# A change to a kernel

A Trainium2 kernel in raw Bass. Each change is traced through the code before it is run; then its result is given, and at the end why.

## The inputs

From the reference program:

~~~python
kernel_name = 'mk_rec_standalone_d1_rec_r8_17aa39'
~~~

The reference program's inputs, by name, type and shape:

~~~text
r_seq: int32 [512, 200]
L0_rec_emb_table: float32 [12500, 128]
L0_rec_s_w: float32 [128, 512]
L0_rec_s_b: float32 [512]
~~~

## The kernel

This version passes the check below. Parts that the changes do not touch are left out, as marked.

~~~python
from contextlib import ExitStack
import concourse.bass as bass
from concourse import mybir
F32 = mybir.dt.float32
F16 = mybir.dt.float16
BF16 = mybir.dt.bfloat16
I32 = mybir.dt.int32
ALU = mybir.AluOpType
ACT = mybir.ActivationFunctionType
AX = mybir.AxisListType.X
P = 128
STEPS = 3
def capsule_routing(nc, r_seq, table, s_w, s_b, out):
    BATCH, SEQ = r_seq.shape
    ITEMS, D = table.shape
    K = s_w.shape[1] // D
    assert D == P and BATCH % P == 0 and s_b.shape[0] == K * D
    CHUNKS = BATCH // P
    SLOTS = 64
    HALVES = P // SLOTS
    TILES = P // HALVES
    PAIRS = TILES * HALVES
    COLS = PAIRS * K
    BLOCK = 8
    BLOCKS = TILES // BLOCK
    FILL = 4
    GONE = -30000.0
    EPS = 1e-12
    TINY = 1e-30
    GROUP = FILL * P
    GROUPS = -(-ITEMS // GROUP)
    STAGES = 8
    UNIT = 500
    UNITS = ITEMS // UNIT
    assert UNITS * UNIT == ITEMS
    STORE = 1
    STORES = UNITS // STORE
    RING = 3
    SLOTS_OUT = 4
    PARTS = 2
    PEAKS = 5
    COEF_SCALE = 256
    SCALES = 5
    assert SEQ * COEF_SCALE < 65504
    GAPS = [{}] + [{("proj", 0): 1, ("logits", 0): 7, ("norm", 1): 8, ("proj", 1): 1}] * (CHUNKS - 2) + [
        {("proj", 0): 1, ("logits", 0): 7, ("norm", 1): 8, ("proj", 1): 1, ("logits", 1): 8, ("norm", 2): 8}]
    FILLS = {("logits", 1): 5, ("norm", 2): 4}
    EARLY = 2
    LATE = {1: 2, 4: 3}
    SPLITS = 2
    assert len(GAPS) == CHUNKS and STORES * STORE == UNITS
    assert all(sum(sum(g.values()) for g in GAPS[:c + 1]) <= c * UNITS for c in range(CHUNKS))
    def group_parts(g):
        return min(GROUP, ITEMS - g * GROUP) // FILL
    assert all(group_parts(g) * FILL == min(GROUP, ITEMS - g * GROUP) for g in range(GROUPS))
    fills = [("table", g) for g in range(GROUPS)]
    fills += [("items", c, q) for c in range(CHUNKS) for q in range(TILES // FILL)]
    fill_at = {f: n for n, f in enumerate(fills)}
    reader = ["dve" if f[0] == "items" and f[1] == 0 and f[2] % 2 == 1 else "act" for f in fills]
    def reads(engine, n):
        return reader[:n + 1].count(engine)
    ctx = ExitStack()
    with ctx:
        def sb(name, shape, dt=F32):
            return ctx.enter_context(nc.sbuf_tensor(name, shape, dt))
        def bank(name, banks=1):
            return ctx.enter_context(nc.psum_tensor(name, [P, banks * 512], F32))
        def sem(name):
            return ctx.enter_context(nc.semaphore(name))
        tableT = sb("tableT", [P, ITEMS])
        ring = sb("ring", [P, RING, BLOCK * D])
        split = sb("split", [P, 2, TILES, PARTS, D], F16)
        first_rows = split[:, 1, :, :, :].rearrange("p t i d -> p (t i d)").bitcast(F32)
        splitT = sb("splitT", [P, TILES, PARTS, P], F16)
        outst = sb("outst", [P, SLOTS_OUT, STORE * UNIT])
        stage = splitT[:, :, :, :].rearrange("p t i d -> p (t i d)").bitcast(F32)
# ... lines 77 to 84 left out
        scale_row = sb("scale_row", [1, SCALES + 2], I32)
        scale = sb("scale", [P, SCALES])
        row_scale, sums_scale, proj_scale, logits_scale, proj_unscale = (scale[:, i:i + 1] for i in range(SCALES))
        row0 = sb("row0", [P, 1])
        masked_u = sb("masked_u", [1, K * D])
        ident = sb("ident", [P, P])
        ones = sb("ones", [P, P])
        tiny = sb("tiny", [P, 1])
        seq = sb("seq", [P, CHUNKS, SEQ], I32)
        scratch = outst[:, :, :].rearrange("p m n -> p (m n)")
# ... lines 95 to 101 left out
        flag = sb("flag", [1, 1], I32)
        index = sb("index", [P, CHUNKS, TILES], I32)
        weight = sb("weight", [P, CHUNKS, TILES, HALVES])
        weight_kb = sb("weight_kb", [P, CHUNKS, PAIRS], BF16)
        masked_k = sb("masked_k", [1, CHUNKS, PAIRS])
        newest_index = sb("newest_index", [P, CHUNKS], I32)
        newest = sb("newest", [P, D])
        newestT = sb("newestT", [P, P])
        sums = sb("sums", [P, COLS])
        squares = sb("squares", [P, COLS])
        bias_row = squares[0:1, :]
        coef = sb("coef", [P, COLS])
        parts = sb("parts", [P, PARTS, COLS], F16)
        caps = sb("caps", [P, COLS])
        caps_sum = sb("caps_sum", [P, COLS])
        length = squares
        expd = squares
        bias_logits = squares
        match_exp = sb("match_exp", [P, COLS])
        factor = sb("factor", [P, COLS])
        shifted = factor
        peak = sb("peak", [P, PAIRS])
        total = sb("total", [P, PAIRS])
        ratio = sb("ratio", [P, PAIRS])
        final = [sb(f"final{c}", [P, P]) for c in range(CHUNKS)]
        trans = [bank("trans0"), bank("trans1")]
        score = [bank("score0"), bank("score1")]
        acc = bank("acc", 2)
        caps_ps = bank("caps_ps")
        norm = bank("norm")
        lists = norm
        seq_in = sem("seq_in")
        params_in = sem("params_in")
        table_in = [sem(f"table_in{i}") for i in range(STAGES)]
        first_gathered = [sem(f"first_gathered{i}") for i in range(BLOCKS)]
        ring_gathered = [sem(f"ring_gathered{i}") for i in range(RING)]
        ident16_ready = sem("ident16_ready")
# ... lines 139 to 154 left out
        bias_ps_ready = sem("bias_ps_ready")
        masked_ps_ready = sem("masked_ps_ready")
        setup_out = sem("setup_out")
        slots_ready = sem("slots_ready")
        slotsT_ready = sem("slotsT_ready")
        index_ready = sem("index_ready")
        newest_index_ready = sem("newest_index_ready")
        weight_ready = sem("weight_ready")
        trans_full = sem("trans_full")
        trans_read = {"act": sem("trans_read_act"), "dve": sem("trans_read_dve")}
        newestT_ps_ready = sem("newestT_ps_ready")
        acc_ready = sem("acc_ready")
        sums_ready = sem("sums_ready")
        caps_ps_ready = sem("caps_ps_ready")
        caps_read = sem("caps_read")
        even_ready = sem("even_ready")
        bias_logits_ps_ready = sem("bias_logits_ps_ready")
        bias_logits_ready = sem("bias_logits_ready")
        squares_ready = sem("squares_ready")
        norm_ready = sem("norm_ready")
        ln_ready = sem("ln_ready")
        length_ready = sem("length_ready")
        caps_ready = sem("caps_ready")
        proj_ps_ready = sem("proj_ps_ready")
        proj_ready = sem("proj_ready")
        logits_ready = sem("logits_ready")
        shifted_ready = sem("shifted_ready")
        expd_ready = sem("expd_ready")
        coef_ready = sem("coef_ready")
        match_in_ready = sem("match_in_ready")
        match_ready = sem("match_ready")
# ... lines 186 to 195 left out
        HALF = 2
        REST = SEQ - P
# ... lines 198 to 208 left out
        g_exponent = shifted[:, 0:HALF * K].rearrange("p (i k) -> p i k", k=K)
        g_logits = caps_ps[:, 8:8 + HALF * K].rearrange("p (i k) -> p i k", k=K)
        g_listed = sem("g_listed")
        g_listed_ps = sem("g_listed_ps")
# ... lines 213 to 242 left out
        G_STEPS = 31
        def wanted(engine):
            engine.wait_ge(flag_ready, 1)
            return engine.If(engine.value_load(flag[0:1, 0:1], min_val=0, max_val=1) != 0)
        def main_path_over(engine):
            for i in range(SLOTS_OUT):
                engine.wait_ge(stored[i], 16 * (CHUNKS * STORES // SLOTS_OUT))
        def by_k(t, k):
            return t.rearrange("p (n k) -> p n k", k=K)[:, :, k]
        def each_k(t):
            return t.rearrange("p (n k) -> p n k", k=K)
        def over_k(t):
            return t.unsqueeze(2).to_broadcast([P, PAIRS, K])
        HK = HALVES * K
        acc_parts = acc[:, :].rearrange("p (t i c) -> p t i c", i=2, c=HK)
        acc_sides = acc[:, :].rearrange("p (t i c) -> p t c i", i=2, c=HK)
        def by_tile(t):
            return t.rearrange("p (t c) -> p t c", c=HK)
        def gathered(b):
            if b < BLOCKS:
                place, done, uses = first_rows[:, b * BLOCK * D:(b + 1) * BLOCK * D], first_gathered[b], 1
            else:
                uses, slot = divmod(b - BLOCKS, RING)
                place, done, uses = ring[:, slot, :], ring_gathered[slot], uses + 1
            return place.rearrange("p (t d) -> p t d", d=D), done, 16 * BLOCK * uses
        def block_part(b, part):
            c, blk = divmod(b, BLOCKS)
            return split[:, c % 2, blk * BLOCK:(blk + 1) * BLOCK, part, :]
        assert SPLITS * 2 * (STEPS - 1) == BLOCKS and sum(FILLS.values()) <= TILES // FILL
        assert BLOCK // FILL == 2
        block = ctx.enter_context(nc.Block())
        @block.sync
        def _(sp):
            sp.dma_start(seq[:, :, :], r_seq.rearrange("(c p) s -> p c s", p=P)).then_inc(seq_in, 16)
            sp.dma_start(w[:, :], s_w).then_inc(params_in, 16)
            sp.dma_start(bias_row, s_b.unsqueeze(0)).then_inc(params_in, 16)
            sp.dma_start(bias_col[:, :], s_b.rearrange("(k e) -> e k", k=K),
                         allow_slow_non_contiguous=True).then_inc(params_in, 16)
            sp.dma_start(row0[:, :], table[0:1, :].rearrange("o d -> d o"),
                         allow_slow_non_contiguous=True).then_inc(params_in, 16)
            for g in range(GROUPS):
                parts, s = group_parts(g), g % STAGES
                if g >= STAGES:
                    sp.wait_ge(trans_full, fill_at[("table", g - STAGES)] + 1)
                sp.dma_start(stage[0:parts, s * GROUP:(s + 1) * GROUP],
                             table[g * GROUP:g * GROUP + parts * FILL, :].rearrange("(p j) d -> p (j d)", j=FILL)
                             ).then_inc(table_in[s], 16)
            for m in range(CHUNKS * STORES):
# ... lines 291 to 304 left out
        def _(pool):
            nc.gpsimd.memset(ident[:, :], 0.0).then_inc(zeroed, 1)
            nc.gpsimd.memset(weight[:, :, :, :], 0.0).then_inc(zeroed, 1)
            pool.wait_ge(zeroed, 1)
            nc.gpsimd.affine_select(out=ident[:, :], in_=ident[:, :], compare_op=ALU.not_equal, fill=1.0, base=0,
                                    pattern=[[-1, P]], channel_multiplier=1).then_inc(ident_ready, 1)
            pool.wait_ge(ident_ready, 1)
            nc.gpsimd.tensor_copy(ident16[:, :], ident[:, :]).then_inc(ident16_ready, 1)
            pool.wait_ge(params_in, 64)
            nc.gpsimd.tensor_copy(bias_rep[:, :, :], bias_col[:, :].unsqueeze(2).to_broadcast([P, K, P])
# ... lines 315 to 346 left out
        def _(act):
            def fill_out(n):
                act.wait_ge(trans_full, n + 1)
                f = fills[n]
                src = trans[n % 2]
                if f[0] == "table":
                    m = FILL * group_parts(f[1])
                    nc.scalar.copy(tableT[:, f[1] * GROUP:f[1] * GROUP + m].rearrange("d (p j) -> d j p", j=FILL),
                                   src[:, 0:m].rearrange("d (j p) -> d j p", j=FILL)).then_inc(trans_read["act"], 1)
                else:
                    nc.scalar.copy(splitT[:, f[2] * FILL:(f[2] + 1) * FILL, :, :].rearrange("p t i s -> p (t i s)"),
                                   src[:, :].bitcast(F16)).then_inc(trans_read["act"], 1)
            def score_out(u):
                j, m = u % UNITS, u // STORE
                act.wait_ge(score_ready, u + 1)
                if j % STORE == 0 and m >= SLOTS_OUT:
                    act.wait_ge(stored[m % SLOTS_OUT], 16 * (m // SLOTS_OUT))
                nc.scalar.copy(outst[:, m % SLOTS_OUT, (j % STORE) * UNIT:(j % STORE + 1) * UNIT],
                               score[u % 2][:, 0:UNIT]).then_inc(score_read, 1)
            def exp_match(c):
                act.wait_ge(match_shifted, c + 1)
                nc.scalar.activation(match_exp[:, :], shifted[:, :], ACT.Exp).then_inc(match_expd, 1)
            act.add_instruction(mybir.InstLoadActFuncSet(name=nc.get_next_instruction_name(), act_func_set_id=6))
            act.wait_ge(wT_ps_ready, 1)
            nc.scalar.copy(wT[:, :], score[0][:, :]).then_inc(setup_out, 1)
            act.wait_ge(bias_ps_ready, 1)
            nc.scalar.activation(bias_all[:, :], score[1][:, :], ACT.Copy, scale=1.0 / COEF_SCALE).then_inc(setup_out, 1)
            act.wait_ge(masked_ps_ready, 1)
            nc.scalar.copy(masked_u[:, :], norm[0:1, :]).then_inc(setup_out, 1)
            for g in range(GROUPS):
                fill_out(g)
            act.wait_ge(scale_ready, 1)
            def high(b):
                place, done, count = gathered(b)
                act.wait_ge(done, count)
                if b >= BLOCKS and b < 2 * BLOCKS:
                    act.wait_ge(low_ready, b - BLOCKS + 1)
                if b >= 2 * BLOCKS and b % BLOCKS == 0:
                    act.wait_ge(acc_ready, STEPS * (b // BLOCKS - 1))
                nc.scalar.activation(block_part(b, 0), place, ACT.Copy, scale=row_scale).then_inc(high_ready, 1)
            for b in range(BLOCKS):
                high(b)
                if b >= 1:
                    fill_out(fill_at[("items", 0, 2 * (b - 1))])
            fill_out(fill_at[("items", 0, 2 * (BLOCKS - 1))])
            unit = iter(range(CHUNKS * UNITS))
            for c in range(CHUNKS):
                next_block = iter(range((c + 1) * BLOCKS, (c + 2) * BLOCKS))
                next_fill = iter(range(TILES // FILL))
                def splits_ahead():
                    if c + 1 < CHUNKS:
                        for _ in range(SPLITS):
                            high(next(next_block))
                def in_wait(wait):
                    for _ in range(FILLS.get(wait, 0) if c + 1 < CHUNKS else 0):
                        fill_out(fill_at[("items", c + 1, next(next_fill))])
                    if c >= 1 and wait == ("norm", 0):
                        for q in range(sum(FILLS.values()), TILES // FILL):
                            fill_out(fill_at[("items", c, q)])
                    for _ in range(GAPS[c].get(wait, 0)):
                        score_out(next(unit))
                for i in range(STEPS):
                    v = c * STEPS + i
                    if i == 0:
                        act.wait_ge(acc_ready, v + 1)
                        nc.scalar.copy(sums[:, 0:PAIRS], acc[:, 0:PAIRS]).then_inc(sums_ready, 1)
                        if c >= 1:
                            exp_match(c - 1)
                    else:
                        splits_ahead()
                    act.wait_ge(caps_ps_ready, v + 1)
                    nc.scalar.activation(squares[:, :], caps_ps[:, :], ACT.Square).then_inc(squares_ready, 1)
                    act.wait_ge(norm_ready, v + 1)
                    nc.scalar.activation(length[:, :], norm[:, :], ACT.Ln, bias=tiny[:, 0:1]).then_inc(ln_ready, 1)
                    act.wait_ge(ln_ready, v + 1)
                    nc.scalar.activation(length[:, :], length[:, :], ACT.Exp, scale=0.5).then_inc(length_ready, 1)
                    in_wait(("norm", i))
                    if i < STEPS - 1:
                        v = c * (STEPS - 1) + i
                        act.wait_ge(proj_ps_ready, v + 1)
                        nc.scalar.copy(parts[:, 0, :], acc[:, 0:COLS]).then_inc(proj_copied, 1)
                        act.wait_ge(bias_logits_ps_ready, v + 1)
                        nc.scalar.copy(bias_logits[:, :], caps_ps[:, :]).then_inc(bias_logits_ready, 1)
                        splits_ahead()
                        in_wait(("proj", i))
                        act.wait_ge(shifted_ready, v + 1)
                        nc.scalar.activation(expd[:, :], shifted[:, :], ACT.Exp).then_inc(expd_ready, 1)
                        in_wait(("logits", i))
            exp_match(CHUNKS - 1)
            for u in unit:
                score_out(u)
            with wanted(act):
                main_path_over(act)
                with act.Fori(0, BATCH) as n:
                    act.wait_ge(g_trans_ready, n + 1)
                    nc.scalar.copy(g_rowsT, trans[0][:, 0:HALF * P]).then_inc(g_rowsT_ready, 1)
                    for i in range(STEPS):
                        act.wait_ge(g_acc_ready, n * STEPS + (i + 1))
                        nc.scalar.copy(sums[:, 0:K], acc[:, 0:K]).then_inc(g_sums_ready, 1)
                        act.wait_ge(g_caps_ps_ready, n * STEPS + (i + 1))
                        nc.scalar.activation(squares[:, 0:K], caps_ps[:, 0:K], ACT.Square).then_inc(g_squares_ready, 1)
                        act.wait_ge(g_norm_ready, n * STEPS + (i + 1))
                        nc.scalar.activation(length[:, 0:K], norm[:, 0:K], ACT.Ln, bias=tiny[:, 0:1]
                                             ).then_inc(g_ln_ready, 1)
                        act.wait_ge(g_ln_ready, n * STEPS + (i + 1))
                        nc.scalar.activation(length[:, 0:K], length[:, 0:K], ACT.Exp, scale=0.5
                                             ).then_inc(g_length_ready, 1)
                        if i < STEPS - 1:
                            act.wait_ge(g_proj_ps_ready, n * (STEPS - 1) + (i + 1))
                            nc.scalar.copy(g_proj, acc[:, 8:8 + K]).then_inc(g_proj_ready, 1)
                            act.wait_ge(g_shifted_ready, n * (STEPS - 1) + (i + 1))
                            nc.scalar.activation(g_exp, g_exponent, ACT.Exp).then_inc(g_expd_ready, 1)
                    act.wait_ge(g_match_shifted, n + 1)
                    nc.scalar.activation(expd[:, 0:K], shifted[:, 0:K], ACT.Exp).then_inc(g_match_expd, 1)
                for u in range(CHUNKS * UNITS):
                    m = u // STORE
                    act.wait_ge(g_score_ready, u + 1)
                    if u % STORE == 0 and m >= SLOTS_OUT:
                        act.wait_ge(g_stored[m % SLOTS_OUT], 16 * (m // SLOTS_OUT))
                    nc.scalar.copy(outst[:, m % SLOTS_OUT, (u % STORE) * UNIT:(u % STORE + 1) * UNIT],
                                   score[u % 2][:, 0:UNIT]).then_inc(g_score_read, 1)
        @block.vector
        def _(dve):
            steps = [0]
            def then(ins):
                steps[0] += 1
                ins.then_inc(dve_done, 1)
                dve.wait_ge(dve_done, steps[0])
            def prepare(c):
                then(nc.vector.tensor_copy(raw, seq[:, c, :]))
                nc.vector.tensor_single_scalar(is_masked, raw, 0.0, ALU.is_equal)
                then(nc.vector.tensor_scalar(keys, raw, 0.0, float(ITEMS), ALU.is_lt, ALU.mult))
                then(nc.vector.tensor_tensor(eff, raw, keys, ALU.add))
                then(nc.vector.tensor_scalar(eff, eff, 0.0, float(ITEMS - 1), ALU.max, ALU.min))
                then(nc.vector.tensor_single_scalar(is_last, eff, float(ITEMS - 1), ALU.is_equal))
                nc.vector.tensor_copy(newest_index[:, c:c + 1], eff[:, SEQ - 1:SEQ]).then_inc(newest_index_ready, 1)
                nc.vector.reduce_sum(counts[:, 0:1], is_masked, axis=AX)
                then(nc.vector.reduce_sum(counts[:, 1:2], is_last, axis=AX))
                then(nc.vector.tensor_tensor(is_last, is_last, is_masked, ALU.add))
                then(nc.vector.scalar_tensor_tensor(keys, is_last, GONE, eff, ALU.mult, ALU.add))
                for r in range(SLOTS // 8):
                    eight = top[:, 1 + 8 * r:9 + 8 * r]
# ... lines 489 to 501 left out
                for h in range(HALVES):
                    here = slice(h * SLOTS, (h + 1) * SLOTS)
                    last = nc.vector.tensor_copy(index[here, c, :], lists[here, h * TILES:(h + 1) * TILES])
                last.then_inc(index_ready, 1)
                for h in range(HALVES):
                    here = slice(h * SLOTS, (h + 1) * SLOTS)
                    last = nc.vector.tensor_scalar_mul(weight[here, c, :, h],
                                                       lists[here, P + h * TILES:P + (h + 1) * TILES],
                                                       float(COEF_SCALE))
                then(last)
                nc.vector.tensor_scalar_mul(weight_kb[:, c, :], weight[:, c, :, :].rearrange("p t h -> p (t h)"), 1.0 / K)
                nc.vector.tensor_scalar_mul(masked_k[0:1, c, :].rearrange("p (t h) -> p h t", h=HALVES),
                                            lists[0:1, 2 * P:3 * P].rearrange("p (h t) -> p h t", h=HALVES),
                                            1.0 / K).then_inc(weight_ready, 1)
            def squash(dst, v):
                dve.wait_ge(ln_ready, v + 1)
                then(nc.vector.tensor_scalar_add(factor[:, :], norm[:, :], 1.0))
                dve.wait_ge(length_ready, v + 1)
                then(nc.vector.scalar_tensor_tensor(factor[:, :], length[:, :], EPS, factor[:, :], ALU.add, ALU.mult))
                then(nc.vector.reciprocal(factor[:, :], factor[:, :]))
                then(nc.vector.tensor_tensor(factor[:, :], norm[:, :], factor[:, :], ALU.mult))
                return nc.vector.tensor_tensor(dst[:, :], caps_ps[:, :], factor[:, :], ALU.mult)
            def shift(src):
                then(nc.vector.reduce_max(peak[:, :], each_k(src), axis=AX))
                return nc.vector.tensor_tensor(each_k(shifted[:, :]), each_k(src), over_k(peak[:, :]), ALU.subtract)
            def table_peak_of(m):
                size = ITEMS // PEAKS
                last_group = min(GROUPS - 1, ((m + 1) * size - 1) // GROUP)
                dve.wait_ge(trans_read["act"], reads("act", fill_at[("table", last_group)]))
                return nc.vector.tensor_reduce(out=table_peak[:, m:m + 1], in_=tableT[:, m * size:(m + 1) * size],
                                               axis=AX, op=ALU.max, apply_absolute_value=True)
            nc.vector.memset(tiny[:, :], TINY)
            nc.vector.memset(ones[:, :], 1.0).then_inc(ones_ready, 1)
            dve.wait_ge(seq_in, 16)
            for c in range(EARLY):
                prepare(c)
            for m in range(PEAKS):
# ... lines 539 to 541 left out
            dve.wait_ge(params_in, 64)
            nc.vector.tensor_reduce(out=peaks[:, 1:2], in_=w[:, :], axis=AX, op=ALU.max, apply_absolute_value=True
                                    ).then_inc(table_peak_ready, 1)
            dve.wait_ge(table_peak_ps_ready, 1)
            t_bits, w_bits = scale_row[0:1, SCALES:SCALES + 1], scale_row[0:1, SCALES + 1:SCALES + 2]
            both = scale_row[0:1, SCALES:SCALES + 2]
            then(nc.vector.reduce_max(both.bitcast(F32), caps_ps[0:1, 0:2 * P].rearrange("p (x n) -> p x n", x=2),
                                      axis=AX))
            then(nc.vector.tensor_single_scalar(both, both, 23, ALU.logical_shift_right))
            nc.vector.tensor_scalar_max(t_bits, t_bits, 64.0)
            then(nc.vector.tensor_scalar_max(w_bits, w_bits, 88.0))
            nc.vector.tensor_scalar(scale_row[0:1, 0:1], t_bits, -1.0, 268.0, ALU.mult, ALU.add)
            nc.vector.tensor_scalar_add(scale_row[0:1, 1:2], t_bits, -22.0)
            nc.vector.tensor_scalar(scale_row[0:1, 2:3], w_bits, -1.0, 264.0, ALU.mult, ALU.add)
            nc.vector.scalar_tensor_tensor(scale_row[0:1, 3:4], t_bits, -151.0, w_bits, ALU.add, ALU.add)
            then(nc.vector.tensor_scalar_add(scale_row[0:1, 4:5], w_bits, -10.0))
            nc.vector.tensor_single_scalar(scale_row[0:1, 0:SCALES], scale_row[0:1, 0:SCALES], 23,
                                           ALU.logical_shift_left).then_inc(scale_row_ready, 1)
            dve.wait_ge(scale_ps_ready, 1)
            nc.vector.tensor_copy(scale[:, :], caps_ps[:, 2 * P:2 * P + SCALES]).then_inc(scale_ready, 1)
            dve.wait_ge(scale_ready, 1)
            dve.wait_ge(setup_out, 3)
            nc.vector.tensor_scalar(w[:, :], w[:, :], sums_scale, None, ALU.mult)
            nc.vector.tensor_scalar(wT[:, :], wT[:, :], proj_scale, None, ALU.mult).then_inc(w_scaled, 1)
            def attend(c):
                dve.wait_ge(match_ready, c + 1)
                shift(norm[:, :]).then_inc(match_shifted, 1)
                dve.wait_ge(match_expd, c + 1)
                nc.vector.reduce_sum(total[:, :], each_k(match_exp[:, :]), axis=AX)
                then(nc.vector.tensor_tensor(factor[:, :], match_exp[:, :], caps[:, :], ALU.mult))
                nc.vector.reciprocal(ratio[:, :], total[:, :])
                then(nc.vector.reduce_sum(peak[:, :], each_k(factor[:, :]), axis=AX))
                nc.vector.tensor_tensor(final[c][:, :].rearrange("e (h t) -> e h t", h=HALVES),
                                        peak[:, :].rearrange("e (t h) -> e h t", h=HALVES),
                                        ratio[:, :].rearrange("e (t h) -> e h t", h=HALVES), ALU.mult
                                        ).then_inc(final_ready, 1)
            def fill_out(n):
                q = fills[n][2]
                dve.wait_ge(trans_full, n + 1)
                nc.vector.tensor_copy(splitT[:, q * FILL:(q + 1) * FILL, :, :].rearrange("p t i s -> p (t i s)"),
                                      trans[n % 2][:, :].bitcast(F16)).then_inc(trans_read["dve"], 1)
            def low(b):
                dve.wait_ge(high_ready, b + 1)
                nc.vector.scalar_tensor_tensor(block_part(b, 1), gathered(b)[0], row_scale, block_part(b, 0),
                                               ALU.mult, ALU.subtract).then_inc(low_ready, 1)
            for b in range(BLOCKS):
                low(b)
# ... lines 589 to 594 left out
            for c in range(CHUNKS):
                next_block = iter(range((c + 1) * BLOCKS, (c + 2) * BLOCKS))
                def splits_ahead():
                    if c + 1 < CHUNKS:
                        for _ in range(SPLITS):
                            low(next(next_block))
# ... lines 601 to 606 left out
                for i in range(STEPS):
                    v = c * STEPS + i
                    if i > 0:
                        dve.wait_ge(acc_ready, v + 1)
                        nc.vector.reduce_sum(by_tile(sums[:, :]), acc_sides, axis=AX).then_inc(sums_ready, 1)
                        splits_ahead()
                    dve.wait_ge(norm_ready, v + 1)
                    if i == 0:
                        squash(caps_sum, v).then_inc(caps_ready, 1)
# ... lines 616 to 619 left out
                    else:
                        squash(caps, v).then_inc(caps_read, 1)
                        dve.wait_ge(caps_read, c + 1)
                    if i < STEPS - 1:
                        x = c * (STEPS - 1) + i + 1
# ... lines 625 to 661 left out
                def settle(ins):
                    setup[0] += 1
                    ins.then_inc(g_setup_done, 1)
                    dve.wait_ge(g_setup_done, setup[0])
# ... lines 666 to 689 left out
                    def then_(ins):
                        done[0] += 1
                        ins.then_inc(g_dve_done, 1)
                        dve.wait_ge(g_dve_done, n * G_STEPS + done[0])
                    def over_tiles(t):
                        return t.unsqueeze(2).to_broadcast([P, HALF, K])
# ... lines 696 to 745 left out
        def _(pe):
            def fill(n):
                f = fills[n]
                if n >= 2:
                    pe.wait_ge(trans_read[reader[n - 2]], reads(reader[n - 2], n - 2))
                if f[0] == "table":
                    g, parts = f[1], group_parts(f[1])
                    pe.wait_ge(table_in[g % STAGES], 16 * (g // STAGES + 1))
                    for j in range(FILL):
                        at = (g % STAGES) * GROUP + j * D
                        last = nc.tensor.transpose(trans[n % 2][:, j * parts:(j + 1) * parts],
                                                   stage[0:parts, at:at + D], ident[0:parts, 0:parts])
                else:
                    pe.wait_ge(low_ready, f[1] * BLOCKS + f[2] * FILL // BLOCK + 1)
                    dst = trans[n % 2][:, :].bitcast(F16)
                    for j in range(FILL * PARTS):
                        last = nc.tensor.transpose(dst[:, j * P:(j + 1) * P],
                                                   split[:, f[1] % 2, f[2] * FILL + j // PARTS, j % PARTS, :],
                                                   ident16[:, :])
                last.then_inc(trans_full, 1)
            def slots_back(c):
                pe.wait_ge(slots_ready, c + 1)
                if c >= 1:
                    pe.wait_ge(weight_ready, c)
                nc.tensor.transpose(lists[:, 0:P], slot_index[:, :, :].rearrange("p h s -> p (h s)"), ident[:, :])
                nc.tensor.transpose(lists[:, P:2 * P], slot_weight[:, :, :].rearrange("p h s -> p (h s)"), ident[:, :])
                nc.tensor.matmul(lists[0:1, 2 * P:3 * P], counts[:, 0:1], ident[:, :], start=True, stop=True
                                 ).then_inc(slotsT_ready, 1)
            def score_unit(u):
                c, j = divmod(u, UNITS)
                if j == 0:
                    pe.wait_ge(final_ready, c + 1)
                if u == 0:
                    pe.wait_ge(trans_read["act"], GROUPS)
                if u >= 2:
                    pe.wait_ge(score_read, u - 1)
                nc.tensor.matmul(score[u % 2][:, 0:UNIT], final[c][:, :], tableT[:, j * UNIT:(j + 1) * UNIT],
                                 start=True, stop=True).then_inc(score_ready, 1)
            def masked_share(c):
                for k in range(K):
                    nc.tensor.matmul(by_k(caps_ps[:, :], k), masked_u[0:1, k * D:(k + 1) * D], masked_k[0:1, c, :],
                                     start=(k == 0), stop=False, skip_group_check=True)
            def tile_products(lhs):
                for t in range(TILES):
                    here = slice(t * HK, (t + 1) * HK)
                    for side in range(PARTS):
                        last = nc.tensor.matmul(acc_parts[:, t, :, :], lhs[:, t, side, :], parts[:, :, here],
                                                start=(side == 0), stop=(side == PARTS - 1))
                return last
# ... lines 795 to 811 left out
            pe.wait_ge(table_peak_ready, 1)
            nc.tensor.matmul(caps_ps[0:1, 0:P], peaks[:, 0:1], ident[:, :], start=True, stop=True)
            nc.tensor.matmul(caps_ps[0:1, P:2 * P], peaks[:, 1:2], ident[:, :], start=True, stop=True
                             ).then_inc(table_peak_ps_ready, 1)
            pe.wait_ge(scale_row_ready, 1)
            nc.tensor.matmul(caps_ps[:, 2 * P:2 * P + SCALES], ones[0:1, :], scale_row[0:1, 0:SCALES].bitcast(F32),
                             start=True, stop=True).then_inc(scale_ps_ready, 1)
            def first_sums(b):
                c, blk = divmod(b, BLOCKS)
                if blk == 0:
                    pe.wait_ge(weight_ready, c + 1)
                pe.wait_ge(high_ready, b + 1)
                pe.wait_ge(low_ready, b + 1)
                for t in range(blk * BLOCK, (blk + 1) * BLOCK):
                    cols = slice(t * HALVES, (t + 1) * HALVES)
                    for part in range(PARTS):
                        last = nc.tensor.matmul(acc[:, cols], split[:, c % 2, t, part, :], weight_kb[:, c, cols],
                                                start=(part == 0), stop=(part == PARTS - 1))
                return last
            pe.wait_ge(ident16_ready, 1)
            for b in range(BLOCKS):
                last = first_sums(b)
                if b == BLOCKS - 1:
                    last.then_inc(acc_ready, 1)
                for q in (2 * b, 2 * b + 1):
                    fill(fill_at[("items", 0, q)])
                if b in LATE:
                    slots_back(LATE[b])
            unit = iter(range(CHUNKS * UNITS))
            for c in range(CHUNKS):
                next_fill = iter(range(TILES // FILL))
                def in_wait(wait):
                    if c + 1 < CHUNKS and wait == ("norm", STEPS - 1):
                        for b in range((c + 1) * BLOCKS, (c + 2) * BLOCKS):
                            last = first_sums(b)
                        last.then_inc(acc_ready, 1)
                    for _ in range(FILLS.get(wait, 0) if c + 1 < CHUNKS else 0):
                        fill(fill_at[("items", c + 1, next(next_fill))])
                    if c >= 1 and wait == ("norm", 0):
                        for q in range(sum(FILLS.values()), TILES // FILL):
                            fill(fill_at[("items", c, q)])
                    for _ in range(GAPS[c].get(wait, 0)):
                        score_unit(next(unit))
                if c == 0:
                    pe.wait_ge(weight_ready, CHUNKS)
                if c >= 1:
                    pe.wait_ge(caps_read, c)
                masked_share(c)
                if c >= 1:
                    pe.wait_ge(match_in_ready, c)
                    nc.tensor.matmul(norm[:, :], ones[:, :], factor[:, :], start=True, stop=True
                                     ).then_inc(match_ready, 1)
                for i in range(STEPS):
                    v = c * STEPS + i
                    if i > 0:
                        pe.wait_ge(coef_ready, c * (STEPS - 1) + i)
                        tile_products(split[:, c % 2]).then_inc(acc_ready, 1)
                    if i == 0:
                        pe.wait_ge(even_ready, c + 1)
                    for k in range(K):
                        nc.tensor.matmul(by_k(caps_ps[:, :], k), bias_all[:, k * D:(k + 1) * D],
                                         coef[:, 0:PAIRS] if i == 0 else by_k(coef[:, :], k),
                                         start=False, stop=False, skip_group_check=True)
                    pe.wait_ge(sums_ready, v + 1)
                    if c == 0 and i == 0:
                        pe.wait_ge(w_scaled, 1)
                    for k in range(K):
                        last = nc.tensor.matmul(by_k(caps_ps[:, :], k), w[:, k * D:(k + 1) * D],
                                                sums[:, 0:PAIRS] if i == 0 else by_k(sums[:, :], k),
                                                start=False, stop=True, skip_group_check=True)
                    last.then_inc(caps_ps_ready, 1)
                    pe.wait_ge(squares_ready, v + 1)
                    if c >= 1 and i == 0:
                        pe.wait_ge(match_shifted, c)
                    if i == 1:
                        pe.wait_ge(newestT_ready, c + 1)
                        pe.wait_ge(flag_ready, 1)
                    nc.tensor.matmul(norm[:, :], ones[:, :], squares[:, :], start=True, stop=True
                                     ).then_inc(norm_ready, 1)
                    in_wait(("norm", i))
                    if i < STEPS - 1:
                        pe.wait_ge(caps_ready, c * (STEPS - 1) + i + 1)
                        for k in range(K):
                            last = nc.tensor.matmul(by_k(acc[:, 0:COLS], k), wT[:, k * D:(k + 1) * D],
                                                    by_k(caps_sum[:, :], k),
                                                    start=True, stop=True)
                        last.then_inc(proj_ps_ready, 1)
                        if c == 0 and i == 0:
                            pe.wait_ge(bias_rep_ready, 1)
                        for k in range(K):
                            last = nc.tensor.matmul(by_k(caps_ps[:, :], k), bias_rep[:, k, :],
                                                    by_k(caps_sum[:, :], k), start=True, stop=True)
                        last.then_inc(bias_logits_ps_ready, 1)
                        if i == 0:
                            if c == 0:
                                pe.wait_ge(overflow_ready, 1)
                                nc.tensor.matmul(lists[0:1, P:P + 1], ones[:, 0:1], overflow_any[:, 0:1],
                                                 start=True, stop=True).then_inc(overflow_ps_ready, 1)
                            pe.wait_ge(newest_in, 16 * (c + 1))
                            nc.tensor.transpose(lists[:, 0:P], newest[:, :], ident[:, :]).then_inc(newestT_ps_ready, 1)
                        in_wait(("proj", i))
                        pe.wait_ge(proj_ready, c * (STEPS - 1) + i + 1)
                        if i == 0:
                            for engine, done in trans_read.items():
                                pe.wait_ge(done, reads(engine, fill_at[("items", c, TILES // FILL - 1)]))
                        tile_products(splitT).then_inc(logits_ready, 1)
                        pe.wait_ge(bias_logits_ready, c * (STEPS - 1) + i + 1)
                        masked_share(c)
                        in_wait(("logits", i))
            pe.wait_ge(match_in_ready, CHUNKS)
            nc.tensor.matmul(norm[:, :], ones[:, :], factor[:, :], start=True, stop=True
                             ).then_inc(match_ready, 1)
            for u in unit:
# ... lines 925 to 988 left out
_INS = ["r_seq", "L0_rec_emb_table", "L0_rec_s_w", "L0_rec_s_b"]
def kernel(**inputs):
# ... lines 991 to 995 left out
    for name in _INS:
        a = np.ascontiguousarray(inputs[name])
        arrays[f"in_{name}"] = a
        args.append(nc.dram_tensor(f"in_{name}", a.shape, mybir.dt.from_np(a.dtype), kind="ExternalInput").ap())
    shape = (inputs["r_seq"].shape[0], inputs["L0_rec_emb_table"].shape[0])
    args.append(nc.dram_tensor("scores", shape, F32, kind="ExternalOutput").ap())
# ... lines 1002 to 1005 left out
~~~

## The check

Each version is built for the chip and then run in the instruction-level simulator with its race detector on. The run must end, and the outputs must be finite and agree with the reference within bounds. A version can fail by a data race, a semaphore race, a deadlock, NaN or inf, wrong values, a read of memory that it has not written, or a refusal by the build. The simulator fills memory that was never written with NaN and refuses most reads of bytes that still belong to an earlier tile. The race detector takes semaphore waits and drains, with what follows from them, as order. Queue order serves between TensorE's matmuls and transposes, except in the row-tile case below; on another engine it does not order a compute instruction's write after an earlier compute instruction's read, whatever the distance. It also counts as data races, when nothing orders them, two engines on one PSUM bank and 32-partition quadrant, reads included; two matmuls from different row tiles of one tiling mode into one bank and quadrant; and two Pool instructions in which different Q7 cores both read or both write the same 16 partitions, the cores being counted from each operand's start partition. A wait on an engine's compute instruction covers its earlier compute instructions. Most reads of SBUF or PSUM bytes last written under another tensor's name are refused, padding included.

## Change 1, to the kernel above

~~~diff
--- before.py
+++ after.py
@@ -42,9 +42,12 @@
     COEF_SCALE = 256
     SCALES = 5
     assert SEQ * COEF_SCALE < 65504
-    GAPS = [{}] + [{("proj", 0): 1, ("logits", 0): 7, ("norm", 1): 8, ("proj", 1): 1}] * (CHUNKS - 2) + [
-        {("proj", 0): 1, ("logits", 0): 7, ("norm", 1): 8, ("proj", 1): 1, ("logits", 1): 8, ("norm", 2): 8}]
-    FILLS = {("logits", 1): 5, ("norm", 2): 4}
+    MIDDLE = {("caps", 0): 1, ("factor", 0): 1, ("proj", 0): 1, ("logits", 0): 7,
+              ("caps", 1): 1, ("norm", 1): 2, ("factor", 1): 1, ("proj", 1): 1, ("logits", 1): 2, ("caps", 2): 1}
+    LAST = dict(MIDDLE)
+    LAST.update({("logits", 1): 7, ("norm", 2): 3, ("norm", 0): 1})
+    GAPS = [{}] + [MIDDLE] * (CHUNKS - 2) + [LAST]
+    FILLS = {("logits", 1): 6, ("norm", 2): 1, ("factor", 2): 2, ("norm", 0): 5}
     EARLY = 2
     LATE = {1: 2, 4: 3}
     SPLITS = 2
@@ -118,6 +121,11 @@
         expd = squares
         bias_logits = squares
         match_exp = sb("match_exp", [P, COLS])
+        QUARTERS = COLS // P
+        square_sum = sb("square_sum", [P, QUARTERS])
+        norm_length = sb("norm_length", [P, QUARTERS])
+        norm_factor = sb("norm_factor", [P, QUARTERS])
+        s_copy = sums
         factor = sb("factor", [P, COLS])
         shifted = factor
         peak = sb("peak", [P, PAIRS])
@@ -167,6 +175,9 @@
         sums_ready = sem("sums_ready")
         caps_ps_ready = sem("caps_ps_ready")
         caps_read = sem("caps_read")
+        caps_copied = sem("caps_copied")
+        factor_ready = sem("factor_ready")
+        factor_ps_ready = sem("factor_ps_ready")
         even_ready = sem("even_ready")
         bias_logits_ps_ready = sem("bias_logits_ps_ready")
         bias_logits_ready = sem("bias_logits_ready")
@@ -265,6 +276,14 @@
                 uses, slot = divmod(b - BLOCKS, RING)
                 place, done, uses = ring[:, slot, :], ring_gathered[slot], uses + 1
             return place.rearrange("p (t d) -> p t d", d=D), done, 16 * BLOCK * uses
+        def own_fills(wait):
+            at = sum(n for (_, i), n in FILLS.items() if i > 0)
+            for other, n in FILLS.items():
+                if other[1] == 0:
+                    if other == wait:
+                        return range(at, at + n)
+                    at += n
+            return range(0)
         def block_part(b, part):
             c, blk = divmod(b, BLOCKS)
             return split[:, c % 2, blk * BLOCK:(blk + 1) * BLOCK, part, :]
@@ -398,10 +417,10 @@
                         for _ in range(SPLITS):
                             high(next(next_block))
                 def in_wait(wait):
-                    for _ in range(FILLS.get(wait, 0) if c + 1 < CHUNKS else 0):
+                    for _ in range(FILLS.get(wait, 0) if c + 1 < CHUNKS and wait[1] > 0 else 0):
                         fill_out(fill_at[("items", c + 1, next(next_fill))])
-                    if c >= 1 and wait == ("norm", 0):
-                        for q in range(sum(FILLS.values()), TILES // FILL):
+                    if wait[1] == 0 and c >= 1:
+                        for q in own_fills(wait):
                             fill_out(fill_at[("items", c, q)])
                     for _ in range(GAPS[c].get(wait, 0)):
                         score_out(next(unit))
@@ -409,6 +428,8 @@
                     v = c * STEPS + i
                     if i == 0:
                         act.wait_ge(acc_ready, v + 1)
+                        if c >= 1:
+                            act.wait_ge(caps_read, c)
                         nc.scalar.copy(sums[:, 0:PAIRS], acc[:, 0:PAIRS]).then_inc(sums_ready, 1)
                         if c >= 1:
                             exp_match(c - 1)
@@ -416,11 +437,16 @@
                         splits_ahead()
                     act.wait_ge(caps_ps_ready, v + 1)
                     nc.scalar.activation(squares[:, :], caps_ps[:, :], ACT.Square).then_inc(squares_ready, 1)
+                    nc.scalar.copy(s_copy[:, :], caps_ps[:, :]).then_inc(caps_copied, 1)
+                    in_wait(("caps", i))
                     act.wait_ge(norm_ready, v + 1)
-                    nc.scalar.activation(length[:, :], norm[:, :], ACT.Ln, bias=tiny[:, 0:1]).then_inc(ln_ready, 1)
+                    nc.scalar.activation(norm_length[:, :], norm[:, 0:QUARTERS], ACT.Ln, bias=tiny[:, 0:1]
+                                         ).then_inc(ln_ready, 1)
                     act.wait_ge(ln_ready, v + 1)
-                    nc.scalar.activation(length[:, :], length[:, :], ACT.Exp, scale=0.5).then_inc(length_ready, 1)
+                    nc.scalar.activation(norm_length[:, :], norm_length[:, :], ACT.Exp, scale=0.5
+                                         ).then_inc(length_ready, 1)
                     in_wait(("norm", i))
+                    in_wait(("factor", i))
                     if i < STEPS - 1:
                         v = c * (STEPS - 1) + i
                         act.wait_ge(proj_ps_ready, v + 1)
@@ -515,12 +541,17 @@
                                             1.0 / K).then_inc(weight_ready, 1)
             def squash(dst, v):
                 dve.wait_ge(ln_ready, v + 1)
-                then(nc.vector.tensor_scalar_add(factor[:, :], norm[:, :], 1.0))
+                nc.vector.tensor_copy(square_sum[:, :], norm[:, 0:QUARTERS])
+                then(nc.vector.tensor_scalar_add(norm_factor[:, :], norm[:, 0:QUARTERS], 1.0))
                 dve.wait_ge(length_ready, v + 1)
-                then(nc.vector.scalar_tensor_tensor(factor[:, :], length[:, :], EPS, factor[:, :], ALU.add, ALU.mult))
-                then(nc.vector.reciprocal(factor[:, :], factor[:, :]))
-                then(nc.vector.tensor_tensor(factor[:, :], norm[:, :], factor[:, :], ALU.mult))
-                return nc.vector.tensor_tensor(dst[:, :], caps_ps[:, :], factor[:, :], ALU.mult)
+                then(nc.vector.scalar_tensor_tensor(norm_factor[:, :], norm_length[:, :], EPS, norm_factor[:, :],
+                                                    ALU.add, ALU.mult))
+                then(nc.vector.reciprocal(norm_factor[:, :], norm_factor[:, :]))
+                nc.vector.tensor_tensor(norm_factor[:, :], square_sum[:, :], norm_factor[:, :], ALU.mult
+                                        ).then_inc(factor_ready, 1)
+                dve.wait_ge(factor_ps_ready, v + 1)
+                dve.wait_ge(caps_copied, v + 1)
+                return nc.vector.tensor_tensor(dst[:, :], s_copy[:, :], norm[:, :], ALU.mult)
             def shift(src):
                 then(nc.vector.reduce_max(peak[:, :], each_k(src), axis=AX))
                 return nc.vector.tensor_tensor(each_k(shifted[:, :]), each_k(src), over_k(peak[:, :]), ALU.subtract)
@@ -845,10 +876,10 @@
                         for b in range((c + 1) * BLOCKS, (c + 2) * BLOCKS):
                             last = first_sums(b)
                         last.then_inc(acc_ready, 1)
-                    for _ in range(FILLS.get(wait, 0) if c + 1 < CHUNKS else 0):
+                    for _ in range(FILLS.get(wait, 0) if c + 1 < CHUNKS and wait[1] > 0 else 0):
                         fill(fill_at[("items", c + 1, next(next_fill))])
-                    if c >= 1 and wait == ("norm", 0):
-                        for q in range(sum(FILLS.values()), TILES // FILL):
+                    if wait[1] == 0 and c >= 1:
+                        for q in own_fills(wait):
                             fill(fill_at[("items", c, q)])
                     for _ in range(GAPS[c].get(wait, 0)):
                         score_unit(next(unit))
@@ -880,15 +911,25 @@
                                                 sums[:, 0:PAIRS] if i == 0 else by_k(sums[:, :], k),
                                                 start=False, stop=True, skip_group_check=True)
                     last.then_inc(caps_ps_ready, 1)
+                    in_wait(("caps", i))
                     pe.wait_ge(squares_ready, v + 1)
                     if c >= 1 and i == 0:
                         pe.wait_ge(match_shifted, c)
                     if i == 1:
                         pe.wait_ge(newestT_ready, c + 1)
                         pe.wait_ge(flag_ready, 1)
-                    nc.tensor.matmul(norm[:, :], ones[:, :], squares[:, :], start=True, stop=True
-                                     ).then_inc(norm_ready, 1)
+                    for q in range(QUARTERS):
+                        last = nc.tensor.matmul(norm[:, q:q + 1], squares[:, q * P:(q + 1) * P], ones[:, 0:1],
+                                                start=True, stop=True)
+                    last.then_inc(norm_ready, 1)
                     in_wait(("norm", i))
+                    pe.wait_ge(factor_ready, v + 1)
+                    for q in range(QUARTERS):
+                        last = nc.tensor.matmul(norm[:, q * P:(q + 1) * P],
+                                                norm_factor[:, q:q + 1].to_broadcast([P, P]), ident[:, :],
+                                                start=True, stop=True)
+                    last.then_inc(factor_ps_ready, 1)
+                    in_wait(("factor", i))
                     if i < STEPS - 1:
                         pe.wait_ge(caps_ready, c * (STEPS - 1) + i + 1)
                         for k in range(K):
~~~

### Trace

1. The diff, hunk by hunk.
 - GAPS becomes MIDDLE and LAST, with new ("caps", i) and ("factor", i) keys. FILLS becomes {logits 1: 6, norm 2: 1, factor 2: 2, norm 0: 5}.
 - New SBUF: square_sum, norm_length and norm_factor, each [P, QUARTERS]. s_copy is another Python name for sums.
 - New semaphores: caps_copied, factor_ready, factor_ps_ready.
 - own_fills(wait) gives the index range of a chunk's own fills, for both ACT and PE.
 - ACT in_wait: keys with i > 0 pull from next_fill; keys with i == 0 use own_fills.
 - ACT: wait on caps_read before writing sums, copy caps_ps to s_copy, Ln and Exp on [P, QUARTERS], two more in_wait calls.
 - DVE squash: works on the small tiles and multiplies s_copy by the broadcast factor in norm.
 - PE in_wait: the same alteration as ACT.
 - PE: norm is produced by QUARTERS matmuls into columns 0..3, then QUARTERS broadcast matmuls fill the bank; new in_wait points.

2. Sizes. SLOTS = 64, so HALVES = 2, TILES = 64, PAIRS = 128, BLOCKS = 8, TILES // FILL = 16. bias_row = squares[0:1, :] receives K * D values and norm is one 512-column bank filled by a COLS-wide matmul, so COLS = 128K with K = 4, and QUARTERS = 4. LATE names slots 2 and 3 after EARLY = 2, so CHUNKS = 4.

3. Do the asserts hold? MIDDLE sums to 1+1+1+7+1+2+1+1+2+1 = 18. LAST is 18 + 5 + 3 + 1 = 27. Cumulative: 0, 18, 36, 63. The passing code needed 67 <= 3 * UNITS, so UNITS >= 23, and 18, 36, 63 stay below 23, 46, 69. `sum(FILLS.values()) <= TILES // FILL` reads 6+1+2+5 = 14 <= 16 and holds. The build does not stop here.

4. Is the new factor arithmetic right? `matmul(norm[:, q:q + 1], squares[:, q * P:(q + 1) * P], ones[:, 0:1])` contracts partitions and leaves the square sum of column q*128+m at [m, q]. With the broadcast column as lhsT and ident as rhs, out[m, n] = norm_factor[n, q], placed at column q*128+n. That is the factor for each column, on every partition. Output 128 columns within one bank, start=True each time with no accumulation afterwards, so the cleared bits do no harm. All operands are fp32 and in SBUF; ident and ones were made in set-up.

5. Does s_copy, sharing bytes and name with sums, race? ACT writes it after `caps_ps_ready, v + 1`, whose PE matmuls were the readers of sums. DVE reads it after caps_copied. The next DVE write, at i > 0, follows acc_ready, which PE raises after its caps_ready wait, so the earlier DVE read is covered. The next ACT write at i = 0 is preceded by the added `act.wait_ge(caps_read, c)`. That closes it.

6. Does the norm bank collide? ACT's Ln read ends at ln_ready, for which DVE waits before its two norm reads. DVE's factor_ready comes later on the same engine, so PE's broadcast write waits for those reads and, through ln_ready, for ACT's. DVE reads the full bank after `factor_ps_ready, v + 1`. PE's lists transpose comes after caps_ready, and at a chunk's end the match matmul follows `caps_read, c`. Ordered.

7. Does caps_ps have a new hazard? ACT reads it twice; PE rewrites it for bias logits after caps_ready, which DVE raises after caps_copied. For i = 2 the next masked_share waits on caps_read, behind the same caps_copied wait. Closed.

8. Small tiles: square_sum is written just before norm_factor without its own wait, but the following `then` wait covers an earlier instruction of that engine. norm_length is rewritten only after the next norm_ready, itself downstream of caps_ready or caps_read. No open pair.

9. Can a score unit at ("caps", 0) block norm? For c = 1, PE waits for `final_ready, 1` before its norm matmul. DVE's attend call lies in left-out lines. PE already needs match_shifted, raised inside attend, before norm_ready, so attend must start ahead of DVE's norm wait; its remaining wait, match_expd, is served by exp_match(0) ahead of the Square. Not a cycle on the printed lines.

10. Are all 16 fills of a chunk issued? For c = 0, keys with i > 0 issue fills of chunk 1: ("logits", 1) gives q = 0..5, ("norm", 2) gives 6, ("factor", 2) gives 7 and 8. Blocks are ready: six of chunk 1's are split before logits 1 and all eight before norm 2, and q = 5 asks for block 2.

11. For c = 1, own_fills(("norm", 0)): at = 6 + 1 + 2 = 9, so it returns range(9, 14), that is q = 9..13. The keys ("caps", 0), ("factor", 0), ("proj", 0) and ("logits", 0) are not in FILLS, so they get range(0). The removed line was `range(sum(FILLS.values()), TILES // FILL)`, formerly range(9, 16), seven fills. Now q = 14 and 15 are issued nowhere, on either PE or ACT. Could chunk 0 have supplied them? Its set-up loop fills only ("items", 0, q), and next_fill stops after nine.

12. What waits for them? At c = 1, i = 0, PE executes `pe.wait_ge(done, reads(engine, fill_at[("items", c, TILES // FILL - 1)]))`. All items readers for c >= 1 are "act". In chunk terms, ACT must have read GROUPS table fills, chunk 0's 8 act fills (even q), and 16 of chunk 1: GROUPS + 24. ACT has incremented trans_read_act GROUPS + 8 + 9 + 5 = GROUPS + 22 times. The wait is two short.

13. Can ACT supply more later? After ("factor", 0) it does the proj copy, the bias copy, high blocks of chunk 2 and score_out in ("proj", 0), then waits `shifted_ready, v + 1`. DVE's shift needs logits_ready, which PE raises only after the blocked wait. No engine increments trans_read_act again. Chunk 0 does not meet this, since its 16 fills were all done in set-up. The same cycle holds on every schedule.

14. Weighing. Steps 3 to 9 find the new arithmetic and synchronisation ordered; no race or build refusal shows in the printed lines. The certain fault is that FILLS totals 14 where 16 are needed, with only a <= assert over it. The forecast is that chunk 0 completes and chunk 1 hangs with PE waiting on trans_read_act at its first logits product.

Verdict before the run: it deadlocks (chance of passing: 3 in 100).

### Result

The version deadlocked.

~~~text
DeadlockException: Deadlock detected!
simulate(): machine quiescent with 7 timeline(s) still parked — deadlock:
  Core 0: ACT waits for DVE, DVE waits for PE, PE waits for ACT.
  The program has branches, so an instruction said to be still to come may never run.
  Core 0: ACT is stuck at I-1606 (Activation, kernel.py:459): shifted_ready (Sem168) is 2 and must be >= 3. DVE I-2959 (TensorTensor, kernel.py:557) would add 1, but comes 4 instructions after I-2952, where DVE is stuck; 5 more instructions would add to it.
  Core 0: DVE is stuck at I-2952 (EventSemaphore, just before kernel.py:670): logits_ready (Sem167) is 2 and must be >= 3. PE I-5134 (Matmult, kernel.py:823) would add 1, but comes 128 instructions after I-5006, where PE is stuck; 5 more instructions would add to it.
  Core 0: PE is stuck at I-5006 (EventSemaphore, just before kernel.py:823): trans_read_act (Sem147) is 47 and must be >= 49. ACT I-1664 (TensorCopy, kernel.py:376) would add 1, but comes 35 instructions after I-1606, where ACT is stuck; 27 more instructions would add to it.
  Core 0: SP is stuck at I-106 (DMACopy, kernel.py:312): score_read (Sem177) is 3 and must be >= 4. ACT I-1608 (TensorCopy, kernel.py:383) would add 1, but comes 1 instruction after I-1606, where ACT is stuck; 96 more instructions would add to it.
  Core 0: PL is stuck at I-1069 (EventSemaphore, just before kernel.py:344): high_ready (Sem128) is 18 and must be >= 19. ACT I-1628 (Activation, kernel.py:405) would add 1, but comes 14 instructions after I-1606, where ACT is stuck; 13 more instructions would add to it.
~~~

## Trying a fix

Steps 11 to 13 found this fault. PE is parked before `tile_products(splitT)` with trans_read_act at 47 of 49, two short because `own_fills` ends at q = 13. ACT (shifted_ready 2 of 3) and DVE (logits_ready 2 of 3) close the cycle. FILLS must total 16; seven at ("norm", 0) restores the former placement.

~~~diff
--- before.py
+++ after.py
@@ -48,5 +48,5 @@
     LAST.update({("logits", 1): 7, ("norm", 2): 3, ("norm", 0): 1})
     GAPS = [{}] + [MIDDLE] * (CHUNKS - 2) + [LAST]
-    FILLS = {("logits", 1): 6, ("norm", 2): 1, ("factor", 2): 2, ("norm", 0): 5}
+    FILLS = {("logits", 1): 6, ("norm", 2): 1, ("factor", 2): 2, ("norm", 0): 7}
     EARLY = 2
     LATE = {1: 2, 4: 3}
@@ -288,5 +288,5 @@
             c, blk = divmod(b, BLOCKS)
             return split[:, c % 2, blk * BLOCK:(blk + 1) * BLOCK, part, :]
-        assert SPLITS * 2 * (STEPS - 1) == BLOCKS and sum(FILLS.values()) <= TILES // FILL
+        assert SPLITS * 2 * (STEPS - 1) == BLOCKS and sum(FILLS.values()) == TILES // FILL
         assert BLOCK // FILL == 2
         block = ctx.enter_context(nc.Block())
~~~

Both engines now issue q = 9 to 15 at ("norm", 0), so trans_read_act reaches 49 before the first logits product of chunk 1, and likewise in chunks 2 and 3. The sum is 6 + 1 + 2 + 7 = 16, so the tightened assert holds. All eight blocks are split by then, and no buffer grows. The remaining risk is a race or wrong value in later chunks, which the deadlock kept from running; steps 5 to 9 argue against it. Chance of passing: 88 in 100.

The patched version passed the check.

The run confirms that every chunk's logits wait is now met and that no race or wrong value lay behind the deadlock; the patched version was not run on a chip. The patch cures the fault. It puts fills 14 and 15 in the ("norm", 0) wait, ahead of PE's broadcast of `norm_factor`. Keeping 5 there and adding a ("factor", 0) entry of 2, listed after ("norm", 0), would place them after it (not run). The passing run does not test the `==` assert by itself.

## Why change 1 failed

A wait for a count can be met only by increments that can run before it. The rule comes from the code: here every later increment of `trans_read["act"]` stands behind the blocked wait. The first kernel was protected by `range(sum(FILLS.values()), TILES // FILL)`, which took whatever remained. The Trainium skill's page on debugging hangs lists an unsatisfiable set of semaphore waits as a cause of hangs, so a chip would hang too (not run).

The trace in hindsight. The forecast before the first run was right, and steps 10 to 13 decided it. Step 13's "No engine increments trans_read_act again" holds for the execution; the program still has 28 such increments, 14 for each of two later chunks, all behind the stuck ACT instruction. Step 9 leaned on left-out lines of DVE's loop. The first result settles its doubt for chunk 1: `score_read` is 3, so ACT had already passed the score copies at caps, factor and proj. The patched version passes, which agrees with the orderings argued in steps 5 to 9 for the later chunks as well.

To carry over. When a change replaces a loop that issues all remaining work with a table of explicit counts, sum the table against the total that a later wait demands. An assert with `<=` does not catch items left over.
